# A change to a kernel

A Trainium2 kernel in raw Bass. Each change is traced through the code before it is run; then its result is given, and at the end why.

## The inputs

From the reference program:

~~~python
kernel_name = 'mk_xattn_seq_d2_seqx_r8_737aa5'
~~~

The reference program's inputs, by name, type and shape:

~~~text
x: float32 [16, 128, 256]
ctx_2048: float32 [16, 128, 256]
mask_Bx1xSxS2_ff0: float32 [16, 1, 128, 128]
L0_xattn_Wq: float32 [256, 256]
L0_xattn_bq: float32 [256]
L0_xattn_Wk: float32 [256, 64]
L0_xattn_bk: float32 [64]
L0_xattn_Wv: float32 [256, 64]
L0_xattn_bv: float32 [64]
L0_xattn_Wo: float32 [256, 256]
L0_xattn_bo: float32 [256]
L0_xattn_gamma: float32 [256]
L0_xattn_beta: float32 [256]
L1_xattn_Wq: float32 [256, 256]
L1_xattn_bq: float32 [256]
L1_xattn_Wk: float32 [256, 64]
L1_xattn_bk: float32 [64]
L1_xattn_Wv: float32 [256, 64]
L1_xattn_bv: float32 [64]
L1_xattn_Wo: float32 [256, 256]
L1_xattn_bo: float32 [256]
L1_xattn_gamma: float32 [256]
L1_xattn_beta: float32 [256]
~~~

## The kernel

This version passes the check below.

~~~python
from contextlib import ExitStack
import concourse.bass as bass
import numpy as np
from concourse import mybir
F32 = mybir.dt.float32
BF16 = mybir.dt.bfloat16
I32 = mybir.dt.int32
ALU = mybir.AluOpType
ACT = mybir.ActivationFunctionType
AX = mybir.AxisListType
P = 128
LAYERS, BATCH, L, S, D = 2, 16, 128, 128, 256
HEADS, KV, HD = 32, 8, 8
GROUP = HEADS // KV
KT = D // P
UNITS = LAYERS * BATCH
PARTS = 3
TERM_ROWS = PARTS * HD * PARTS
MAX_ROW = TERM_ROWS
STACK_ROWS = MAX_ROW + PARTS
RING, KEY_RING, PARTS_RING, CONTEXT_RING = 5, 3, 4, 8
STORES = 4
AHEAD = 3
STRIPS, PAIR = 4, 2
STRIP = 32
V_COLS = PAIR * (STRIPS * STRIP + HD)
KVD = KV * HD
SCALE = float(HD) ** -0.5
EPS = 1e-6
TWO_ONES = float(np.array([0x3F803F80], np.uint32).view(np.float32)[0])
CONTEXT_LOADS = (((0, 1), None), ((1, 3), None), ((3, 5), None), ((5, 8), None), ((8, 12), 1), ((12, 16), 4))
X_T_LOADS = (((0, 1), None), ((1, 3), None), ((3, 5), None), ((5, 9), 1), ((9, 13), 4), ((13, 16), 8))
X_LOADS = (((0, 2), 1), ((2, 5), 2), ((5, 8), 4), ((8, 12), 6), ((12, 16), 9))
ROWS_PHASE, W_O_PHASE, LATER_W_PHASE = 0, 2, 9
K_SLOT, V_SLOT = 5, 3
KV_PLAN = {t: ((2 * t + 3, 2, 2), (2 * t + 4, 5, 5)) for t in range(3)}
K_PLAN = {(t, slot): b for t, plan in KV_PLAN.items() for b, slot, _ in plan}
V_PLAN = {(t, slot): b for t, plan in KV_PLAN.items() for b, _, slot in plan}
for n, late in enumerate(range(9, BATCH)):
    K_PLAN[3 + 3 * (n // 2) + n % 2, K_SLOT] = late
    V_PLAN[4 + 3 * (n // 2) + n % 2, V_SLOT] = late
O_BANK_PHASES = 2
CLEARED = (0, 8, 12, 16)
CLEAR_STEPS = 1 + LAYERS * PAIR
LAST_PHASE = UNITS + 4
def live(u):
    return 0 <= u < UNITS
def first_layer(u):
    return 0 <= u < BATCH
def need(engine, sem, count):
    if count > 0:
        engine.wait_ge(sem, count)
def group_of(loads, b):
    return next(n for n, ((low, high), _) in enumerate(loads) if low <= b < high)
def q_reads(u):
    return max(4 * u - 2, 0)
def keys_of(t):
    return [K_PLAN[t, slot] for slot in range(KV) if (t, slot) in K_PLAN]
def projected(plan, t, slot):
    return AHEAD + sum((at, s) < (t, slot) for at, s in plan)
def cross_attention(nc, x, x_t, c_t, mask, w_q, w_kv, w_o, b_q, b_k, b_v, rows, out):
    with ExitStack() as ctx:
        def sb(name, shape, dt):
            return ctx.enter_context(nc.sbuf_tensor(name, shape, dt))
        def sem(name):
            return ctx.enter_context(nc.semaphore(name))
        q_scratch = nc.dram_tensor("q_scratch", (UNITS, PARTS, P, KT * L), BF16).ap()
        k_scratch = nc.dram_tensor("k_scratch", (BATCH, PARTS, LAYERS, HD, KV * S), BF16).ap()
        x_sb = sb("x_sb", [P, BATCH, D], F32)
        xT_sb = sb("xT_sb", [P, BATCH, KT, L], F32)
        cT_sb = sb("cT_sb", [P, CONTEXT_RING, KT, S], F32)
        mask_sb = sb("mask_sb", [P, BATCH, S], F32)
        wq_sb = sb("wq_sb", [P, LAYERS, KT, D], F32)
        wkv_sb = sb("wkv_sb", [P, KT, 2, LAYERS * KVD], F32)
        wo_sb = sb("wo_sb", [P, LAYERS, KT, D], F32)
        bq_sb = sb("bq_sb", [P, LAYERS, KT], F32)
        bq_scaled = sb("bq_scaled", [P, LAYERS, KT], F32)
        bk_sb = sb("bk_sb", [LAYERS * KVD, 1], F32)
        bv_sb = sb("bv_sb", [P, LAYERS, KVD], F32)
        rows_sb = sb("rows_sb", [P, LAYERS, 3, D], F32)
        identf = sb("identf", [P, P], F32)
        qT = sb("qT", [P, 2, KT * L], F32)
        kT = sb("kT", [P, KEY_RING, S], F32)
        q_rest = sb("q_rest", [P, KT * L], F32)
        k_rest = sb("k_rest", [P, S], F32)
        head_q_rest = sb("head_q_rest", [P, L], F32)
        head_k_rest = sb("head_k_rest", [P, S], F32)
        q_parts = sb("q_parts", [P, 2, PARTS, KT * L], BF16)
        k_parts = sb("k_parts", [P, PARTS_RING, PARTS, S], BF16)
        q_stack = sb("q_stack", [P, RING, HEADS, L], BF16)
        k_stack = sb("k_stack", [P, RING, KV, S], BF16)
        row_max = sb("row_max", [P, 2, HEADS], F32)
        max_neg = sb("max_neg", [PARTS * HEADS, L], F32)
        max_rest = sb("max_rest", [HEADS, L], F32)
        max_parts = sb("max_parts", [PARTS * HEADS, 2, L], BF16)
        v_ones = sb("v_ones", [P, LAYERS, BATCH, V_COLS], F32)
        probs = sb("probs", [P, 2, KV, GROUP * L], F32)
        oT_sb = sb("oT_sb", [P, GROUP * L], F32)
        recip = sb("recip", [P, 16, PAIR], F32)
        attn = sb("attn", [P, D], F32)
        attnT = sb("attnT", [P, KT, L], F32)
        x_bo = sb("x_bo", [P, 2, D], F32)
        z = sb("z", [P, D], F32)
        stats = sb("stats", [P, 6], F32)
        mean_var = sb("mean_var", [P, 2], F32)
        var_eps = sb("var_eps", [P, 1], F32)
        minus_half = sb("minus_half", [P, 1], F32)
        rstd = sb("rstd", [P, 1], F32)
        normed = sb("normed", [P, D], F32)
        scaled = sb("scaled", [P, D], F32)
        mask_top = sb("mask_top", [P, 2], F32)
        mask_any = sb("mask_any", [P, 2], F32)
        mask_most = sb("mask_most", [P, 1], F32)
        no_mask_flag = sb("no_mask_flag", [P, 1], I32)
        def bank(name):
            return ctx.enter_context(nc.psum_tensor(name, [P, 512], F32))
        s_bank = [bank("s_bank0"), bank("s_bank1")]
        t_bank = [bank("t_bank0"), bank("t_bank1")]
        oT_bank = bank("oT_bank")
        o_bank = bank("o_bank")
        qk_bank = bank("qk_bank")
        misc_bank = bank("misc_bank")
        weights_loaded = sem("weights_loaded")
        kv_weights_loaded = sem("kv_weights_loaded")
        biases_loaded = sem("biases_loaded")
        bv_loaded = sem("bv_loaded")
        rows_loaded = sem("rows_loaded")
        wo_loaded = sem("wo_loaded")
        later_weights_loaded = sem("later_weights_loaded")
        context_loaded = [sem(f"context_loaded{n}") for n in range(len(CONTEXT_LOADS))]
        x_t_loaded = [sem(f"x_t_loaded{n}") for n in range(len(X_T_LOADS))]
        x_loaded = [sem(f"x_loaded{n}") for n in range(len(X_LOADS))]
        mask_loaded = [sem("mask_loaded0"), sem("mask_loaded1")]
        ident_step = sem("ident_step")
        k_padded = sem("k_padded")
        v_padded = sem("v_padded")
        v_padded_later = sem("v_padded_later")
        bias_scaled = sem("bias_scaled")
        mask_step = sem("mask_step")
        mask_reduced = sem("mask_reduced")
        flag_ready = sem("flag_ready")
        q_projected = sem("q_projected")
        k_projected = sem("k_projected")
        v_projected = sem("v_projected")
        q_read = sem("q_read")
        k_read = sem("k_read")
        v_ready = sem("v_ready")
        head_q_split = sem("head_q_split")
        head_k_split = sem("head_k_split")
        q_split = sem("q_split")
        k_split = sem("k_split")
        q_stored = [sem("q_stored0"), sem("q_stored1")]
        k_stored = [sem(f"k_stored{n}") for n in range(STORES)]
        q_loaded = sem("q_loaded")
        k_loaded = sem("k_loaded")
        scores_ready = sem("scores_ready")
        max_done = sem("max_done")
        maxT_ready = sem("maxT_ready")
        max_negated = sem("max_negated")
        max_split = sem("max_split")
        max_loaded = sem("max_loaded")
        scoresT_ready = sem("scoresT_ready")
        exp_done = sem("exp_done")
        oT_ready = sem("oT_ready")
        oT_copied = sem("oT_copied")
        o_ready = sem("o_ready")
        recip_done = sem("recip_done")
        o_normed = sem("o_normed")
        attnT_ready = sem("attnT_ready")
        attnT_copied = sem("attnT_copied")
        proj_ready = sem("proj_ready")
        x_bo_ready = sem("x_bo_ready")
        norm_step = sem("norm_step")
        rstd_step = sem("rstd_step")
        affine_step = sem("affine_step")
        yT_ready = sem("yT_ready")
        yT_copied = sem("yT_copied")
        y_left = sem("y_left")
        NORM_STEPS = 4
        SPLIT_STEPS = 3
        MAX_STEPS = 4
        def wait_k_split(engine, b):
            if b == 0:
                engine.wait_ge(head_k_split, SPLIT_STEPS)
            else:
                engine.wait_ge(k_split, SPLIT_STEPS * b)
        def load_keys(engine, u):
            b, layer = u % BATCH, u // BATCH
            if layer == 0:
                engine.wait_ge(k_stored[b % STORES], 16 * (b // STORES + 1))
            if u == 0:
                engine.wait_ge(k_padded, 1)
            need(engine, k_loaded, 16 * PARTS * u)
            for part in range(PARTS):
                engine.dma_start(k_stack[part * HD * PARTS:(part + 1) * HD * PARTS, u % RING].rearrange("p h s -> p (h s)"),
                                 k_scratch[b, :, layer].rearrange("c d n -> d c n")).then_inc(k_loaded, 16)
        block = ctx.enter_context(nc.Block())
        @block.sync
        def _(sp):
            def load_context(n):
                (low, high), _ = CONTEXT_LOADS[n]
                first = low % CONTEXT_RING
                need(sp, k_projected, high - CONTEXT_RING)
                need(sp, v_projected, high - CONTEXT_RING)
                sp.dma_start(cT_sb[:, first:first + high - low], c_t.rearrange("p (b k) l -> p b k l", b=BATCH)[:, low:high]
                             ).then_inc(context_loaded[n], 16)
            def load_x_t(n):
                (low, high), _ = X_T_LOADS[n]
                sp.dma_start(xT_sb[:, low:high], x_t.rearrange("p (b k) l -> p b k l", b=BATCH)[:, low:high]
                             ).then_inc(x_t_loaded[n], 16)
            def load_x(n):
                (low, high), _ = X_LOADS[n]
                sp.dma_start(x_sb[:, low:high], x[low:high].rearrange("b l d -> l b d")).then_inc(x_loaded[n], 16)
            def store_q(u):
                if u == 0:
                    sp.wait_ge(head_q_split, 2 + SPLIT_STEPS)
                sp.wait_ge(q_split, SPLIT_STEPS * (u + 1))
                sp.dma_start(q_scratch[u].rearrange("a p n -> p a n"), q_parts[:, u % 2]).then_inc(q_stored[u % 2], 16)
            def store_k(b):
                wait_k_split(sp, b)
                need(sp, k_stored[b % STORES], 16 * (b // STORES))
                sp.dma_start(k_scratch[b].rearrange("c a d (h s) -> (a d h) c s", h=KV), k_parts[:, b % PARTS_RING]
                             ).then_inc(k_stored[b % STORES], 16)
            def load_q(u):
                need(sp, scoresT_ready, KV * (u - RING + 1))
                sp.wait_ge(q_stored[u % 2], 16 * (u // 2 + 1))
                need(sp, q_loaded, 16 * u)
                sp.dma_start(q_stack[0:TERM_ROWS, u % RING].rearrange("p h l -> p (h l)"),
                             q_scratch[u].rearrange("a (d h) n -> (a d) (h n)", d=HD).unsqueeze(1)
                             .broadcast_to([PARTS * HD, PARTS, HEADS * L])).then_inc(q_loaded, 16)
            def load_max(u):
                sp.wait_ge(max_split, MAX_STEPS * (u + 1))
                need(sp, max_loaded, 16 * u)
                sp.dma_start(q_stack[MAX_ROW:STACK_ROWS, u % RING],
                             max_parts[:, u % 2].rearrange("p (o l) -> p o l", o=1)).then_inc(max_loaded, 16)
            def head():
                sp.dma_start(wq_sb[:, 0], w_q[0].rearrange("(k p) n -> p k n", p=P)).then_inc(weights_loaded, 16)
                load_x_t(0)
                sp.dma_start(wkv_sb[:].rearrange("p k a n -> p k (a n)"),
                             w_kv.rearrange("(k p) n -> p k n", p=P)).then_inc(kv_weights_loaded, 16)
                load_context(0)
                store_q(0)
                store_k(0)
                load_x_t(1)
                load_context(1)
                load_q(0)
                sp.dma_start(bv_sb[:].rearrange("p a n -> p (a n)"), b_v.partition_broadcast(P)).then_inc(bv_loaded, 16)
                load_x_t(2)
                load_context(2)
                store_q(1)
                store_k(1)
                load_q(1)
                load_context(3)
                store_q(2)
                store_k(2)
            def phase(t):
                if live(t - 1):
                    load_max(t - 1)
                if live(t + 2):
                    load_q(t + 2)
                    load_keys(sp, t + 2)
                for n, (_, at) in enumerate(CONTEXT_LOADS):
                    if at == t:
                        load_context(n)
                for n, (_, at) in enumerate(X_T_LOADS):
                    if at == t:
                        load_x_t(n)
                u = t - 5
                if live(u) and not first_layer(u):
                    sp.wait_ge(affine_step, 2 * (u + 1))
                    sp.dma_start(out[u - BATCH], x_sb[:, u - BATCH]).then_inc(y_left, 16)
                if t == ROWS_PHASE:
                    sp.dma_start(rows_sb[:].rearrange("p a r n -> p (a r n)"),
                                 rows.partition_broadcast(P)).then_inc(rows_loaded, 16)
                for n, (_, at) in enumerate(X_LOADS):
                    if at == t:
                        load_x(n)
                if t == W_O_PHASE:
                    sp.dma_start(wo_sb[:, 0], w_o[0].rearrange("(k p) n -> p k n", p=P)).then_inc(wo_loaded, 16)
                if t == LATER_W_PHASE:
                    sp.dma_start(wq_sb[:, 1], w_q[1].rearrange("(k p) n -> p k n", p=P)).then_inc(later_weights_loaded, 16)
                    sp.dma_start(wo_sb[:, 1], w_o[1].rearrange("(k p) n -> p k n", p=P)).then_inc(later_weights_loaded, 16)
                if live(t + AHEAD):
                    store_q(t + AHEAD)
                for b in keys_of(t):
                    store_k(b)
            head()
            for t in range(LAST_PHASE + 1):
                phase(t)
            sp.wait_ge(y_left, 16 * BATCH)
            for n in range(STORES):
                sp.wait_ge(k_stored[n], 16 * BATCH // STORES)
            for n in range(2):
                sp.wait_ge(q_stored[n], 16 * UNITS // 2)
        @block.gpsimd
        def _(pool):
            def split(f, rest, parts, step, done):
                need(pool, step, done)
                nc.gpsimd.tensor_tensor(rest, f, parts[0], ALU.subtract).then_inc(step, 1)
                nc.gpsimd.tensor_tensor(parts[1], f, parts[0], ALU.subtract).then_inc(step, 1)
                pool.wait_ge(step, done + 2)
                nc.gpsimd.tensor_tensor(parts[2], rest, parts[1], ALU.subtract).then_inc(step, 1)
            def split_q(u):
                pool.wait_ge(q_read, q_reads(u + 1))
                n = L if u == 0 else KT * L
                split(qT[:, u % 2, 0:n], q_rest[:, 0:n], [q_parts[:, u % 2, a, 0:n] for a in range(PARTS)],
                      q_split, SPLIT_STEPS * u)
            def split_k(b):
                pool.wait_ge(k_read, 2 * (b + 1))
                split(kT[:, b % KEY_RING], k_rest[:], [k_parts[:, b % PARTS_RING, a] for a in range(PARTS)],
                      k_split, SPLIT_STEPS * (b - 1))
            def split_max(u):
                parts, done = max_parts[:, u % 2], MAX_STEPS * u
                pool.wait_ge(max_negated, u + 1)
                need(pool, max_loaded, 16 * (u - 1))
                nc.gpsimd.tensor_copy(parts, max_neg[:]).then_inc(max_split, 1)
                pool.wait_ge(max_split, done + 1)
                nc.gpsimd.tensor_tensor(max_rest[:], max_neg[0:HEADS], parts[0:HEADS], ALU.subtract).then_inc(max_split, 1)
                pool.wait_ge(max_split, done + 2)
                nc.gpsimd.tensor_tensor(parts[0:2 * HEADS], max_neg[0:2 * HEADS], parts[0:2 * HEADS], ALU.subtract
                                        ).then_inc(max_split, 1)
                pool.wait_ge(max_split, done + 3)
                nc.gpsimd.tensor_tensor(parts[0:HEADS], max_rest[:], parts[0:HEADS], ALU.subtract).then_inc(max_split, 1)
            def add_bias(u):
                layer, b = u // BATCH, u % BATCH
                if u == 0:
                    pool.wait_ge(rows_loaded, 16)
                if layer == 0:
                    pool.wait_ge(x_loaded[group_of(X_LOADS, b)], 16)
                else:
                    pool.wait_ge(affine_step, 2 * (b + 1))
                need(pool, norm_step, NORM_STEPS * (u - 2) + 1)
                nc.gpsimd.tensor_tensor(x_bo[:, u % 2], x_sb[:, b], rows_sb[:, layer, 0], ALU.add).then_inc(x_bo_ready, 1)
            def inverse_deviation(u):
                pool.wait_ge(norm_step, NORM_STEPS * u + 3)
                nc.gpsimd.tensor_scalar(var_eps[:], mean_var[:, 1:2], EPS, None, ALU.add).then_inc(rstd_step, 1)
                pool.wait_ge(rstd_step, 2 * u + 1)
                nc.gpsimd.tensor_tensor(rstd[:], var_eps[:], minus_half[:], ALU.pow).then_inc(rstd_step, 1)
            def affine(u):
                layer, b = u // BATCH, u % BATCH
                pool.wait_ge(norm_step, NORM_STEPS * (u + 1))
                nc.gpsimd.tensor_tensor(scaled[:], normed[:], rows_sb[:, layer, 1], ALU.mult).then_inc(affine_step, 1)
                pool.wait_ge(affine_step, 2 * u + 1)
                pool.wait_ge(x_bo_ready, u + 1)
                nc.gpsimd.tensor_tensor(x_sb[:, b], scaled[:], rows_sb[:, layer, 2], ALU.add).then_inc(affine_step, 1)
            def clear_values(n):
                low, high = CLEARED[n + 1:n + 3]
                nc.gpsimd.memset(v_ones[:, :, low:high], 0.0).then_inc(v_padded_later, 1)
                pool.wait_ge(v_padded_later, n * CLEAR_STEPS + 1)
                for layer in range(LAYERS):
                    for a in range(PAIR):
                        first = a * STRIPS * STRIP + PAIR * HD + a
                        nc.gpsimd.memset(v_ones[:, layer, low:high, first:first + 3 * STRIP + 1:STRIP], 1.0
                                         ).then_inc(v_padded_later, 1)
            def head():
                nc.gpsimd.memset(identf[:], 0.0).then_inc(ident_step, 1)
                nc.gpsimd.memset(minus_half[:], -0.5)
                pool.wait_ge(ident_step, 1)
                nc.gpsimd.affine_select(out=identf[:], in_=identf[:], compare_op=ALU.not_equal, fill=1.0, base=0,
                                        pattern=[[-1, P]], channel_multiplier=1).then_inc(ident_step, 1)
                clear_values(0)
                clear_values(1)
                split_q(0)
                pool.wait_ge(mask_step, 2)
                nc.gpsimd.partition_all_reduce(mask_any[:], mask_top[:], P, bass.bass_isa.ReduceOp.max
                                               ).then_inc(mask_reduced, 1)
                for u in range(1, AHEAD):
                    split_q(u)
                    split_k(u)
            def phase(t):
                if live(t - 5):
                    affine(t - 5)
                if live(t - 1):
                    split_max(t - 1)
                if live(t - 4):
                    inverse_deviation(t - 4)
                if live(t - 3):
                    add_bias(t - 3)
                if live(t + AHEAD):
                    split_q(t + AHEAD)
                for b in keys_of(t):
                    split_k(b)
            head()
            for t in range(LAST_PHASE + 1):
                phase(t)
        @block.scalar
        def _(act):
            def exp(u, kv):
                act.wait_ge(scoresT_ready, KV * u + kv + 1)
                if kv == 0:
                    need(act, oT_ready, u - 1)
                nc.scalar.activation(probs[:, u % 2, kv], t_bank[kv % 2][:], ACT.Exp).then_inc(exp_done, 1)
            def read_q(u, k, bank):
                layer = u // BATCH
                act.wait_ge(q_projected, 1 if u == 0 else 2 * (u + 1))
                if k == 0 and u >= 2:
                    act.wait_ge(q_split, SPLIT_STEPS * (u - 1))
                    act.wait_ge(q_stored[u % 2], 16 * (u // 2))
                    if u == 2:
                        act.wait_ge(head_q_split, 2 + SPLIT_STEPS)
                for q in (qT[:, u % 2, k * L:(k + 1) * L], q_parts[:, u % 2, 0, k * L:(k + 1) * L]):
                    nc.scalar.activation(q, bank[:, k * L:(k + 1) * L], ACT.Identity,
                                         bias=bq_scaled[:, layer, k:k + 1], scale=SCALE).then_inc(q_read, 1)
            def read_k(b, source):
                act.wait_ge(k_projected, b + 1)
                if b >= KEY_RING:
                    wait_k_split(act, b - KEY_RING)
                if b >= PARTS_RING:
                    act.wait_ge(k_stored[b % STORES], 16 * ((b - PARTS_RING) // STORES + 1))
                for k in (kT[:, b % KEY_RING], k_parts[:, b % PARTS_RING, 0]):
                    nc.scalar.activation(k, source[:, 0:S], ACT.Identity, bias=bk_sb[:, 0:1]).then_inc(k_read, 1)
            def copy_oT(u):
                act.wait_ge(oT_ready, u + 1)
                need(act, o_ready, u)
                nc.scalar.activation(oT_sb[:], oT_bank[:], ACT.Copy).then_inc(oT_copied, 1)
            def copy_attnT(u):
                act.wait_ge(attnT_ready, u + 1)
                need(act, proj_ready, u)
                nc.scalar.activation(attnT[:], o_bank[:, 0:D].rearrange("p (k l) -> p k l", k=KT),
                                     ACT.Copy).then_inc(attnT_copied, 1)
            def copy_yT(u):
                act.wait_ge(yT_ready, u + 1)
                nc.scalar.activation(xT_sb[:, u], qk_bank[:, 0:D].rearrange("p (k l) -> p k l", k=KT),
                                     ACT.Copy).then_inc(yT_copied, 1)
            def head():
                act.dma_start(bq_sb[:], b_q).then_inc(biases_loaded, 16)
                act.dma_start(bk_sb[:], b_k).then_inc(biases_loaded, 16)
                act.wait_ge(biases_loaded, 32)
                nc.scalar.activation(bq_scaled[:], bq_sb[:], ACT.Copy, scale=SCALE).then_inc(bias_scaled, 1)
                for n in range(2):
                    low, high = n * BATCH // 2, (n + 1) * BATCH // 2
                    act.dma_start(mask_sb[:, low:high], mask[low:high].rearrange("b o l s -> l (b o) s")
                                  ).then_inc(mask_loaded[n], 16)
                act.wait_ge(bias_scaled, 1)
                read_q(0, 0, t_bank[0])
                read_k(0, qk_bank)
                load_keys(act, 0)
                read_q(1, 0, o_bank)
                read_q(1, 1, o_bank)
                read_k(1, oT_bank)
                read_q(2, 0, qk_bank)
                read_q(2, 1, qk_bank)
                read_k(2, t_bank[0])
                load_keys(act, 1)
            def phase(t):
                def slot(kv):
                    if live(t - 2):
                        exp(t - 2, kv)
                    if kv == 1 and first_layer(t - 6):
                        copy_yT(t - 6)
                    if kv == 2 and live(t - 3):
                        copy_oT(t - 3)
                    if kv in (4, 5) and live(t + AHEAD):
                        read_q(t + AHEAD, kv - 4, qk_bank)
                    if kv == 6 and live(t - 3):
                        copy_attnT(t - 3)
                    if t <= O_BANK_PHASES:
                        if (t, kv) in K_PLAN:
                            read_k(K_PLAN[t, kv], o_bank)
                    elif kv == KV - 1 and (t, K_SLOT) in K_PLAN:
                        read_k(K_PLAN[t, K_SLOT], misc_bank)
                for kv in range(KV):
                    slot(kv)
            head()
            for t in range(LAST_PHASE + 1):
                phase(t)
        @block.vector
        def _(dve):
            def maximum(u, kv):
                dve.wait_ge(scores_ready, KV * u + kv + 1)
                if kv == 0:
                    need(dve, maxT_ready, u - 1)
                nc.vector.tensor_reduce(row_max[:, u % 2, GROUP * kv:GROUP * (kv + 1)],
                                        s_bank[kv % 2][:].rearrange("p (g s) -> p g s", g=GROUP),
                                        AX.X, ALU.max).then_inc(max_done, 1)
            def negate_max(u):
                dve.wait_ge(maxT_ready, u + 1)
                need(dve, max_split, MAX_STEPS * u)
                nc.vector.tensor_scalar(max_neg[:], misc_bank[0:PARTS * HEADS, 0:L], -1.0, None,
                                        ALU.mult).then_inc(max_negated, 1)
            def normalise(u):
                o = o_bank[:].rearrange("p (n c) -> p n c", c=STRIP)
                dve.wait_ge(o_ready, u + 1)
                nc.vector.reciprocal(recip[:], o[:, :, PAIR * HD:PAIR * (HD + 1)]).then_inc(recip_done, 1)
                dve.wait_ge(recip_done, u + 1)
                need(dve, attnT_ready, u)
                nc.vector.tensor_tensor(attn[:].rearrange("p (n a d) -> p n a d", a=PAIR, d=HD),
                                        o[:, :, 0:PAIR * HD].rearrange("p n (a d) -> p n a d", a=PAIR),
                                        recip[:].unsqueeze(3).broadcast_to([P, 16, PAIR, HD]),
                                        ALU.mult).then_inc(o_normed, 1)
            def add_input(u):
                dve.wait_ge(proj_ready, u + 1)
                dve.wait_ge(x_bo_ready, u + 1)
                need(dve, norm_step, NORM_STEPS * u)
                nc.vector.tensor_tensor(z[:], o_bank[:, 0:D], x_bo[:, u % 2], ALU.add).then_inc(norm_step, 1)
            def moments(u):
                done = NORM_STEPS * u
                dve.wait_ge(norm_step, done + 1)
                nc.vector.bn_stats(stats[:], z[:]).then_inc(norm_step, 1)
                dve.wait_ge(norm_step, done + 2)
                nc.vector.bn_aggr(mean_var[:], stats[:]).then_inc(norm_step, 1)
            def standardise(u):
                dve.wait_ge(rstd_step, 2 * (u + 1))
                need(dve, affine_step, 2 * u - 1)
                nc.vector.tensor_scalar(normed[:], z[:], mean_var[:, 0:1], rstd[:, 0:1],
                                        ALU.subtract, ALU.mult).then_inc(norm_step, 1)
            def values(b, source):
                dve.wait_ge(v_projected, b + 1)
                for n in range(2):
                    if b == CLEARED[n + 1]:
                        dve.wait_ge(v_padded_later, (n + 1) * CLEAR_STEPS)
                for layer in range(LAYERS):
                    to = v_ones[:, layer, b].rearrange("p (a x) -> p a x", a=PAIR)[:, :, 0:STRIPS * STRIP]
                    nc.vector.tensor_tensor(
                        to.rearrange("p a (j c) -> p a j c", c=STRIP)[:, :, :, 0:HD],
                        source[:, layer * KVD:(layer + 1) * KVD].rearrange("p (a j d) -> p a j d", a=PAIR, d=HD),
                        bv_sb[:, layer].rearrange("p (a j d) -> p a j d", a=PAIR, d=HD),
                        ALU.add).then_inc(v_ready, 1)
            def clear_values():
                nc.vector.memset(v_ones[:, :, CLEARED[0]:CLEARED[1]], 0.0).then_inc(v_padded, 1)
                dve.wait_ge(v_padded, 1)
                for layer in range(LAYERS):
                    for a in range(PAIR):
                        first = a * STRIPS * STRIP + PAIR * HD + a
                        nc.vector.memset(v_ones[:, layer, CLEARED[0]:CLEARED[1], first:first + 3 * STRIP + 1:STRIP], 1.0
                                         ).then_inc(v_padded, 1)
            def head_query():
                q = qT[:, 0, L:2 * L]
                parts = [q_parts[:, 0, a, L:2 * L] for a in range(PARTS)]
                dve.wait_ge(bias_scaled, 1)
                dve.wait_ge(q_projected, 2)
                nc.vector.tensor_scalar(q, t_bank[1][:, L:2 * L], SCALE, bq_scaled[:, 0, 1:2],
                                        ALU.mult, ALU.add).then_inc(head_q_split, 1)
                dve.wait_ge(head_q_split, 1)
                nc.vector.tensor_copy(parts[0], q).then_inc(head_q_split, 1)
                dve.wait_ge(head_q_split, 2)
                nc.vector.tensor_tensor(head_q_rest[:], q, parts[0], ALU.subtract).then_inc(head_q_split, 1)
                nc.vector.tensor_tensor(parts[1], q, parts[0], ALU.subtract).then_inc(head_q_split, 1)
                dve.wait_ge(head_q_split, 4)
                nc.vector.tensor_tensor(parts[2], head_q_rest[:], parts[1], ALU.subtract).then_inc(head_q_split, 1)
            def head_key():
                parts = [k_parts[:, 0, a] for a in range(PARTS)]
                dve.wait_ge(k_read, 2)
                nc.vector.tensor_tensor(head_k_rest[:], kT[:, 0], parts[0], ALU.subtract).then_inc(head_k_split, 1)
                nc.vector.tensor_tensor(parts[1], kT[:, 0], parts[0], ALU.subtract).then_inc(head_k_split, 1)
                dve.wait_ge(head_k_split, 2)
                nc.vector.tensor_tensor(parts[2], head_k_rest[:], parts[1], ALU.subtract).then_inc(head_k_split, 1)
            def head():
                clear_values()
                head_query()
                head_key()
                nc.vector.memset(k_stack[64:96].rearrange("p r h l -> p (r h l)").bitcast(F32), TWO_ONES
                                 ).then_inc(k_padded, 1)
                dve.wait_ge(bv_loaded, 16)
                dve.wait_ge(v_padded, CLEAR_STEPS)
                values(0, misc_bank)
                for n in range(2):
                    dve.wait_ge(mask_loaded[n], 16)
                    nc.vector.tensor_reduce(mask_top[:, n:n + 1], mask_sb[:, n * BATCH // 2:(n + 1) * BATCH // 2],
                                            AX.XY, ALU.max, apply_absolute_value=True).then_inc(mask_step, 1)
                values(1, s_bank[1])
                values(2, t_bank[1])
                dve.wait_ge(mask_reduced, 1)
                nc.vector.tensor_tensor(mask_most[:], mask_any[:, 0:1], mask_any[:, 1:2], ALU.max).then_inc(mask_step, 1)
                dve.wait_ge(mask_step, 3)
                nc.vector.tensor_scalar(no_mask_flag[:], mask_most[:], 0.0, None, ALU.is_equal).then_inc(flag_ready, 1)
            def phase(t):
                def slot(kv):
                    if kv == 5 and live(t - 3):
                        normalise(t - 3)
                    if live(t):
                        maximum(t, kv)
                    if kv == 1 and live(t - 1):
                        negate_max(t - 1)
                    if kv == 1 and live(t - 4):
                        add_input(t - 4)
                    if kv == 2 and live(t - 4):
                        moments(t - 4)
                    if kv == 6 and live(t - 4):
                        standardise(t - 4)
                    if (t, kv - 1) in V_PLAN:
                        values(V_PLAN[t, kv - 1], misc_bank)
                for kv in range(KV):
                    slot(kv)
            head()
            for t in range(LAST_PHASE + 1):
                phase(t)
        @block.tensor
        def _(pe):
            def scores(u, kv, masked):
                n, r = KV * u + kv, u % RING
                if kv == 0:
                    pe.wait_ge(q_loaded, 16 * (u + 1))
                    pe.wait_ge(k_loaded, 16 * PARTS * (u + 1))
                if n == 1:
                    pe.wait_ge(v_ready, 2 * LAYERS)
                need(pe, max_done, n - 1)
                for g in range(GROUP):
                    mm = nc.tensor.matmul(s_bank[kv % 2][:, g * S:(g + 1) * S],
                                          q_stack[0:TERM_ROWS, r, GROUP * kv + g], k_stack[0:TERM_ROWS, r, kv],
                                          start=(g == 0), stop=(g == GROUP - 1 and not masked), skip_group_check=True)
                if masked:
                    mm = nc.tensor.matmul(s_bank[kv % 2][:].rearrange("p (g s) -> p g s", g=GROUP), identf[:],
                                          mask_sb[:, u % BATCH].unsqueeze(1).broadcast_to([P, GROUP, S]),
                                          start=False, stop=True, skip_group_check=True)
                mm.then_inc(scores_ready, 1)
            def scoresT(u, kv, masked):
                n, r = KV * u + kv, u % RING
                if kv == 0:
                    pe.wait_ge(max_loaded, 16 * (u + 1))
                if n == 0:
                    pe.wait_ge(k_read, 6)
                if n == 1:
                    pe.wait_ge(v_ready, 3 * LAYERS)
                need(pe, exp_done, n - 1)
                mm = nc.tensor.matmul(t_bank[kv % 2][:], k_stack[0:STACK_ROWS, r, kv],
                                      q_stack[0:STACK_ROWS, r, GROUP * kv:GROUP * (kv + 1)],
                                      start=True, stop=not masked)
                if masked:
                    mm = nc.tensor.matmul(t_bank[kv % 2][:].rearrange("p (g l) -> p g l", g=GROUP),
                                          mask_sb[:, u % BATCH], identf[:].unsqueeze(1).broadcast_to([P, GROUP, L]),
                                          start=False, stop=True)
                mm.then_inc(scoresT_ready, 1)
            def query(u, n, bank, first):
                layer, b = u // BATCH, u % BATCH
                for k in range(KT):
                    mm = nc.tensor.matmul(bank[:, n * L:(n + 1) * L], wq_sb[:, layer, k, n * P:(n + 1) * P],
                                          xT_sb[:, b, k], start=(first and k == 0), stop=(k == KT - 1),
                                          skip_group_check=True)
                mm.then_inc(q_projected, 1)
            def key(b, bank):
                for k in range(KT):
                    mm = nc.tensor.matmul(bank[:, 0:S], wkv_sb[:, k, 0], cT_sb[:, b % CONTEXT_RING, k],
                                          start=(k == 0), stop=(k == KT - 1))
                mm.then_inc(k_projected, 1)
            def value(b, bank):
                for k in range(KT):
                    mm = nc.tensor.matmul(bank[:, 0:LAYERS * KVD], cT_sb[:, b % CONTEXT_RING, k], wkv_sb[:, k, 1],
                                          start=(k == 0), stop=(k == KT - 1))
                mm.then_inc(v_projected, 1)
            def project_q(u, n):
                layer, b = u // BATCH, u % BATCH
                if n == 0:
                    pe.wait_ge(q_read, q_reads(u))
                    need(pe, yT_copied, min(u - 8, BATCH))
                    if u == BATCH:
                        pe.wait_ge(later_weights_loaded, 32)
                    if layer == 0:
                        pe.wait_ge(x_t_loaded[group_of(X_T_LOADS, b)], 16)
                    else:
                        pe.wait_ge(yT_copied, b + 1)
                query(u, n, qk_bank, n == 0)
            def project_k(b, t):
                pe.wait_ge(context_loaded[group_of(CONTEXT_LOADS, b)], 16)
                pe.wait_ge(k_read, 2 * b)
                if t <= O_BANK_PHASES:
                    pe.wait_ge(q_read, q_reads(2))
                    key(b, o_bank)
                else:
                    pe.wait_ge(max_negated, t)
                    pe.wait_ge(v_ready, LAYERS * projected(V_PLAN, t, K_SLOT))
                    key(b, misc_bank)
            def project_v(b, t, slot):
                need(pe, max_negated, t)
                if t > O_BANK_PHASES:
                    pe.wait_ge(k_read, 2 * projected(K_PLAN, t, slot))
                pe.wait_ge(v_ready, LAYERS * b)
                value(b, misc_bank)
            def transpose_max(u):
                pe.wait_ge(max_done, KV * (u + 1))
                need(pe, max_negated, u)
                pe.wait_ge(k_read, 2 * projected(K_PLAN, u + 1, 0))
                pe.wait_ge(v_ready, LAYERS * projected(V_PLAN, u + 1, 0))
                for a in range(PARTS):
                    mm = nc.tensor.matmul(misc_bank[a * HEADS:(a + 1) * HEADS, 0:L], row_max[:, u % 2], identf[:],
                                          start=True, stop=True)
                mm.then_inc(maxT_ready, 1)
            def probs_v(u, a):
                pe.wait_ge(exp_done, KV * u + STRIPS * (a + 1))
                if a == 0:
                    need(pe, oT_copied, u)
                    if u == 0:
                        pe.wait_ge(k_read, 4)
                    if first_layer(u):
                        pe.wait_ge(v_ready, LAYERS * (u + 1))
                for j in range(STRIPS):
                    kv = a * STRIPS + j
                    mm = nc.tensor.matmul(oT_bank[STRIP * j:STRIP * (j + 1)],
                                          v_ones[:, u // BATCH, u % BATCH, kv * STRIP:(kv + 1) * STRIP],
                                          probs[:, u % 2, kv], start=(a == 0), stop=(a == PAIR - 1))
                if a == PAIR - 1:
                    mm.then_inc(oT_ready, 1)
            def transpose_o(u):
                pe.wait_ge(oT_copied, u + 1)
                need(pe, norm_step, NORM_STEPS * (u - 1) + 1)
                pe.wait_ge(k_read, 2 * projected(K_PLAN, O_BANK_PHASES + 1, 0))
                for g in range(GROUP):
                    mm = nc.tensor.transpose(o_bank[:, g * P:(g + 1) * P], oT_sb[:, g * L:(g + 1) * L], identf[:])
                mm.then_inc(o_ready, 1)
            def transpose_attn(u):
                pe.wait_ge(o_normed, u + 1)
                for k in range(KT):
                    mm = nc.tensor.transpose(o_bank[:, k * L:(k + 1) * L], attn[:, k * P:(k + 1) * P], identf[:])
                mm.then_inc(attnT_ready, 1)
            def project_out(u):
                pe.wait_ge(attnT_copied, u + 1)
                if u == 0:
                    pe.wait_ge(wo_loaded, 16)
                for k in range(KT):
                    mm = nc.tensor.matmul(o_bank[:, 0:D], attnT[:, k], wo_sb[:, u // BATCH, k],
                                          start=(k == 0), stop=(k == KT - 1))
                mm.then_inc(proj_ready, 1)
            def transpose_y(u):
                pe.wait_ge(affine_step, 2 * (u + 1))
                pe.wait_ge(q_read, q_reads(u + 9))
                for k in range(KT):
                    mm = nc.tensor.transpose(qk_bank[:, k * L:(k + 1) * L], x_sb[:, u, k * P:(k + 1) * P], identf[:])
                mm.then_inc(yT_ready, 1)
            def head():
                pe.wait_ge(weights_loaded, 16)
                pe.wait_ge(x_t_loaded[0], 16)
                for n in range(KT):
                    query(0, n, t_bank[n], True)
                pe.wait_ge(kv_weights_loaded, 16)
                pe.wait_ge(context_loaded[0], 16)
                key(0, qk_bank)
                value(0, misc_bank)
                pe.wait_ge(x_t_loaded[1], 16)
                for n in range(KT):
                    query(1, n, o_bank, n == 0)
                pe.wait_ge(context_loaded[1], 16)
                key(1, oT_bank)
                value(1, s_bank[1])
                pe.wait_ge(k_read, 2)
                for n in range(KT):
                    query(2, n, qk_bank, n == 0)
                pe.wait_ge(q_read, 2)
                key(2, t_bank[0])
                pe.wait_ge(head_q_split, 1)
                value(2, t_bank[1])
            def phase(t, masked):
                def slot(kv):
                    if live(t):
                        scores(t, kv, masked)
                    if live(t - 2):
                        scoresT(t - 2, kv, masked)
                    if (t, kv) in K_PLAN:
                        project_k(K_PLAN[t, kv], t)
                    if (t, kv) in V_PLAN:
                        project_v(V_PLAN[t, kv], t, kv)
                slot(0)
                if first_layer(t - 6):
                    transpose_y(t - 6)
                if live(t - 4):
                    project_out(t - 4)
                slot(1)
                if live(t - 1):
                    transpose_max(t - 1)
                if live(t - 3):
                    probs_v(t - 3, 1)
                slot(2)
                if live(t + AHEAD):
                    project_q(t + AHEAD, 0)
                slot(3)
                if live(t + AHEAD):
                    project_q(t + AHEAD, 1)
                slot(4)
                if live(t - 3):
                    transpose_o(t - 3)
                slot(5)
                slot(6)
                if live(t - 2):
                    probs_v(t - 2, 0)
                if live(t - 3):
                    transpose_attn(t - 3)
                slot(7)
            head()
            pe.wait_ge(ident_step, 2)
            pe.wait_ge(flag_ready, 1)
            no_mask = pe.value_load(no_mask_flag[0:1, 0:1])
            with pe.If(no_mask):
                for t in range(LAST_PHASE + 1):
                    phase(t, False)
            with pe.Else():
                for t in range(LAST_PHASE + 1):
                    phase(t, True)
def kernel(**inputs):
    import concourse.bacc as bacc
    from concourse.bass_utils import run_bass_kernel_spmd
    def both(name):
        return [np.asarray(inputs[f"L{n}_xattn_{name}"]) for n in range(LAYERS)]
    q_order = np.arange(D).reshape(HEADS // 2, 2, HD).transpose(1, 2, 0).reshape(-1)
    k_order = np.arange(KVD).reshape(KV, HD).T.reshape(-1)
    o_order = np.arange(D).reshape(PAIR, STRIPS, GROUP, HD).transpose(2, 1, 0, 3).reshape(-1)
    x, context = np.asarray(inputs["x"]), np.asarray(inputs["ctx_2048"])
    def features_first(a):
        return a.reshape(BATCH, L, KT, P).transpose(3, 0, 2, 1).reshape(P, BATCH * KT, L)
    arrays = {
        "x": x,
        "x_t": features_first(x),
        "c_t": features_first(context),
        "mask": np.asarray(inputs["mask_Bx1xSxS2_ff0"]),
        "w_q": np.stack([w[:, q_order] for w in both("Wq")]),
        "w_kv": np.concatenate([w[:, k_order] for w in both("Wk")] + both("Wv"), axis=1),
        "w_o": np.stack([w[o_order] for w in both("Wo")]),
        "b_q": np.stack([b[q_order].reshape(KT, P) for b in both("bq")]).transpose(2, 0, 1),
        "b_k": np.concatenate([b[k_order] for b in both("bk")])[:, None],
        "b_v": np.concatenate(both("bv")),
        "rows": np.stack([np.concatenate(r) for r in zip(both("bo"), both("gamma"), both("beta"))]).reshape(-1),
    }
    nc = bacc.Bacc("TRN2", target_bir_lowering=False, num_devices=1)
    arrays = {name: np.ascontiguousarray(a) for name, a in arrays.items()}
    args = [nc.dram_tensor(name, a.shape, mybir.dt.from_np(a.dtype), kind="ExternalInput").ap()
            for name, a in arrays.items()]
    result = nc.dram_tensor("result", (BATCH, L, D), F32, kind="ExternalOutput").ap()
    cross_attention(nc, *args, result)
    done = run_bass_kernel_spmd(nc, [arrays], core_ids=[0])
    return done.results[0]["result"]
~~~

## The check

Each version is built for the chip and then run in the instruction-level simulator with its race detector on. The run must end, and the outputs must be finite and agree with the reference within bounds. A version can fail by a data race, a semaphore race, a deadlock, NaN or inf, wrong values, a read of memory that it has not written, or a refusal by the build. The simulator fills memory that was never written with NaN and refuses most reads of bytes that still belong to an earlier tile.

## Change 1, to the kernel above

~~~diff
--- before.py
+++ after.py
@@ -243,8 +243,8 @@
                 store_k(0)
                 load_x_t(1)
                 load_context(1)
+                sp.dma_start(bv_sb[:].rearrange("p a n -> p (a n)"), b_v.partition_broadcast(P)).then_inc(bv_loaded, 16)
                 load_q(0)
-                sp.dma_start(bv_sb[:].rearrange("p a n -> p (a n)"), b_v.partition_broadcast(P)).then_inc(bv_loaded, 16)
                 load_x_t(2)
                 load_context(2)
                 store_q(1)
@@ -504,7 +504,8 @@
                 need(dve, affine_step, 2 * u - 1)
                 nc.vector.tensor_scalar(normed[:], z[:], mean_var[:, 0:1], rstd[:, 0:1],
                                         ALU.subtract, ALU.mult).then_inc(norm_step, 1)
-            def values(b, source):
+            def values(b, place):
+                first = place * LAYERS * KVD
                 dve.wait_ge(v_projected, b + 1)
                 for n in range(2):
                     if b == CLEARED[n + 1]:
@@ -513,7 +514,8 @@
                     to = v_ones[:, layer, b].rearrange("p (a x) -> p a x", a=PAIR)[:, :, 0:STRIPS * STRIP]
                     nc.vector.tensor_tensor(
                         to.rearrange("p a (j c) -> p a j c", c=STRIP)[:, :, :, 0:HD],
-                        source[:, layer * KVD:(layer + 1) * KVD].rearrange("p (a j d) -> p a j d", a=PAIR, d=HD),
+                        misc_bank[:, first + layer * KVD:first + (layer + 1) * KVD]
+                        .rearrange("p (a j d) -> p a j d", a=PAIR, d=HD),
                         bv_sb[:, layer].rearrange("p (a j d) -> p a j d", a=PAIR, d=HD),
                         ALU.add).then_inc(v_ready, 1)
             def clear_values():
@@ -551,19 +553,18 @@
                 head_key()
                 nc.vector.memset(k_stack[64:96].rearrange("p r h l -> p (r h l)").bitcast(F32), TWO_ONES
                                  ).then_inc(k_padded, 1)
-                dve.wait_ge(bv_loaded, 16)
-                dve.wait_ge(v_padded, CLEAR_STEPS)
-                values(0, misc_bank)
                 for n in range(2):
                     dve.wait_ge(mask_loaded[n], 16)
                     nc.vector.tensor_reduce(mask_top[:, n:n + 1], mask_sb[:, n * BATCH // 2:(n + 1) * BATCH // 2],
                                             AX.XY, ALU.max, apply_absolute_value=True).then_inc(mask_step, 1)
-                values(1, s_bank[1])
-                values(2, t_bank[1])
                 dve.wait_ge(mask_reduced, 1)
                 nc.vector.tensor_tensor(mask_most[:], mask_any[:, 0:1], mask_any[:, 1:2], ALU.max).then_inc(mask_step, 1)
                 dve.wait_ge(mask_step, 3)
                 nc.vector.tensor_scalar(no_mask_flag[:], mask_most[:], 0.0, None, ALU.is_equal).then_inc(flag_ready, 1)
+                dve.wait_ge(bv_loaded, 16)
+                dve.wait_ge(v_padded, CLEAR_STEPS)
+                for b in range(AHEAD):
+                    values(b, b)
             def phase(t):
                 def slot(kv):
                     if kv == 5 and live(t - 3):
@@ -579,7 +580,7 @@
                     if kv == 6 and live(t - 4):
                         standardise(t - 4)
                     if (t, kv - 1) in V_PLAN:
-                        values(V_PLAN[t, kv - 1], misc_bank)
+                        values(V_PLAN[t, kv - 1], 0)
                 for kv in range(KV):
                     slot(kv)
             head()
@@ -592,8 +593,6 @@
                 if kv == 0:
                     pe.wait_ge(q_loaded, 16 * (u + 1))
                     pe.wait_ge(k_loaded, 16 * PARTS * (u + 1))
-                if n == 1:
-                    pe.wait_ge(v_ready, 2 * LAYERS)
                 need(pe, max_done, n - 1)
                 for g in range(GROUP):
                     mm = nc.tensor.matmul(s_bank[kv % 2][:, g * S:(g + 1) * S],
@@ -611,7 +610,7 @@
                 if n == 0:
                     pe.wait_ge(k_read, 6)
                 if n == 1:
-                    pe.wait_ge(v_ready, 3 * LAYERS)
+                    pe.wait_ge(head_q_split, 1)
                 need(pe, exp_done, n - 1)
                 mm = nc.tensor.matmul(t_bank[kv % 2][:], k_stack[0:STACK_ROWS, r, kv],
                                       q_stack[0:STACK_ROWS, r, GROUP * kv:GROUP * (kv + 1)],
@@ -633,10 +632,12 @@
                     mm = nc.tensor.matmul(bank[:, 0:S], wkv_sb[:, k, 0], cT_sb[:, b % CONTEXT_RING, k],
                                           start=(k == 0), stop=(k == KT - 1))
                 mm.then_inc(k_projected, 1)
-            def value(b, bank):
+            def value(b, place):
+                width = LAYERS * KVD
                 for k in range(KT):
-                    mm = nc.tensor.matmul(bank[:, 0:LAYERS * KVD], cT_sb[:, b % CONTEXT_RING, k], wkv_sb[:, k, 1],
-                                          start=(k == 0), stop=(k == KT - 1))
+                    mm = nc.tensor.matmul(misc_bank[:, place * width:(place + 1) * width], cT_sb[:, b % CONTEXT_RING, k],
+                                          wkv_sb[:, k, 1], start=(k == 0 and place == 0), stop=(k == KT - 1),
+                                          skip_group_check=True)
                 mm.then_inc(v_projected, 1)
             def project_q(u, n):
                 layer, b = u // BATCH, u % BATCH
@@ -665,7 +666,7 @@
                 if t > O_BANK_PHASES:
                     pe.wait_ge(k_read, 2 * projected(K_PLAN, t, slot))
                 pe.wait_ge(v_ready, LAYERS * b)
-                value(b, misc_bank)
+                value(b, 0)
             def transpose_max(u):
                 pe.wait_ge(max_done, KV * (u + 1))
                 need(pe, max_negated, u)
@@ -724,20 +725,19 @@
                 pe.wait_ge(kv_weights_loaded, 16)
                 pe.wait_ge(context_loaded[0], 16)
                 key(0, qk_bank)
-                value(0, misc_bank)
+                value(0, 0)
                 pe.wait_ge(x_t_loaded[1], 16)
                 for n in range(KT):
                     query(1, n, o_bank, n == 0)
                 pe.wait_ge(context_loaded[1], 16)
                 key(1, oT_bank)
-                value(1, s_bank[1])
+                value(1, 1)
                 pe.wait_ge(k_read, 2)
                 for n in range(KT):
                     query(2, n, qk_bank, n == 0)
                 pe.wait_ge(q_read, 2)
                 key(2, t_bank[0])
-                pe.wait_ge(head_q_split, 1)
-                value(2, t_bank[1])
+                value(2, 2)
             def phase(t, masked):
                 def slot(kv):
                     if live(t):
~~~

### Trace

1. Hunks in order.
 - SP head: the `bv_sb` DMA (`bv_loaded`) moves one place earlier, ahead of `load_q(0)`.
 - `values(b, place)` reads `misc_bank` at columns `place*128 + layer*64`.
 - DVE head: the mask work and `flag_ready` come first, then `values(0,0)`, `values(1,1)`, `values(2,2)`. `s_bank[1]` and `t_bank[1]` no longer hold values.
 - DVE phase: `values(..., 0)`.
 - `scores`: the n==1 wait on `v_ready` is dropped.
 - `scoresT`: the n==1 wait becomes `head_q_split >= 1`.
 - `value(b, place)` writes `misc_bank` columns 128*place on, with `start` only for place 0 and k 0.
 - `project_v` uses place 0.
 - PE head: places 0, 1 and 2; the `head_q_split` wait is dropped.

2. Moved DMA. Could SP stall? Ahead of it come `store_q(0)`, `store_k(0)`, `load_x_t(1)` and `load_context(1)`. The first two wait on `head_q_split` 5, `q_split` 3 and `head_k_split` 3. DVE raises the head ones in `head_query` and `head_key`, before it waits on `bv_loaded`. Pool raises `q_split` after `q_read` 2. There is no cycle.

3. Shapes. `LAYERS*KVD` = 128. The places take columns 0:128, 128:256 and 256:384, all inside the 512 fp32 of one bank. For layer 1, place 2, the read is 320:384, 64 columns, rearranged to (2,4,8), which matches `bv_sb` and the target. Each instruction has one PSUM input and one SBUF input on DVE, and its output is in SBUF, so the operands are legal.

4. Written bits. `value(0,0)` with k=0 has `start=True`; the Trainium skill's PSUM page says this clears the bits of the whole 2 KiB bank in the written quadrants. M is 128 (S), so all four quadrants are covered. `value(1,1)` with k=0 and no start finds clear bits on columns 128:256 and overwrites; k=1 adds. `value(2,2)` does the same on 256:384. PE finishes matmuls in program order, so the clear comes before both. Between them the PE head writes only `o_bank`, `oT_bank`, `qk_bank` and `t_bank[0]`. The arithmetic is right, and `skip_group_check=True` covers the open form.

5. Next writers of `misc_bank`. `V_PLAN[0,2]` is 3, so `project_v(3,0,2)` waits `v_ready >= 6`, raised by the three head `values`, two each. `V_PLAN[0,5]` is 4 and waits for 8, raised by DVE at slot 3 or after of phase 0. `transpose_max(0)` in phase 1 waits `v_ready >= 2*projected(V_PLAN,1,0)` = 2*(3+2) = 10. No later start clears or overwrites an unread place.
 A middle trip: t=4 holds `V_PLAN[4,3]` = 9, with waits `max_negated >= 4` and `v_ready >= 18`, unchanged. The last, b=15 at t=13, uses place 0 the same way.

6. Dropped wait in `scores`. `s_bank[1]` formerly held `value(1)`. Who touches it now before n=1? Nobody: the first write is `scores(0,1)` and the first read is `maximum(0,1)` after `scores_ready` 2. At n=2 `max_done >= 1` guards bank 0. This wait is no longer needed for that bank.

7. `scoresT` n==1 writes `t_bank[1]`. Its earlier contents come from `query(0,1)`, read only by `head_query`, whose first instruction raises `head_q_split` to 1. The later instructions there read `qT` or what was made from it, not `t_bank[1]`. So the new wait orders exactly the right read. `t_bank[0]` still has `k_read >= 6` at n==0.

8. Deadlock in the head. DVE now waits on `mask_reduced` before any `values`. Pool reaches the reduce after `split_q(0)`, which needs `q_read` 2, and `mask_step` 2, which DVE gives. PE waits on `flag_ready` after its head, and its head needs `k_read` 2 and `q_read` 2 from ACT. No instruction in that chain needs `v_ready`. `mask_step` reaches 3 before the flag is made. ACT's `read_k(2)` itself waits only for `k_projected` 3. The chain ends.
 In phase 0 DVE runs its `values` first, then `maximum(0,0)`; PE's `scores(0,2)` waits on `max_done` 1. That delays but does not block.

9. Uninitialised reads. `v_ones[...,0:8]` is cleared by DVE, with `v_padded >= 5` waited before `values(0,0)`. `bv_sb` is covered by `bv_loaded >= 16`. The 1-columns are raised by the same semaphore. `probs_v(0,0)` waits `v_ready >= 2`. These are closed.

10. Head reads against head writes in one bank. PE writes in the order `value(0,0)`, then `value(1,1)`, then `value(2,2)`, all into `misc_bank`, all partitions. DVE's `values(0,0)` has only `dve.wait_ge(v_projected, b + 1)`, here 1. Can it read columns 0:128 while PE writes 128:256?
 Every wait ahead of it on DVE has to be followed. `q_projected` 2 is met by `query(0)`. `k_read` 2 needs `read_k(0)`, hence `key(0)`. `mask_loaded` comes from ACT DMAs that wait only on biases. `mask_reduced` needs pool past `split_q(0)`, hence `q_read` 2. `bv_loaded` needs SP past `store_k(0)`, and `load_context(1)` there is only issued. None of them needs `v_projected` 2, `k_projected` 2 or `q_projected` 4.

11. The other direction: does PE wait for DVE before `value(1,1)`? It waits on `x_t_loaded[1]`, `context_loaded[1]` and, before `value(2,2)`, `k_read` 2 and `q_read` 2. There is no `v_ready` wait. So `value(1,1)` and `value(2,2)` are unordered with `values(0,0)`, and `value(2,2)` with `values(1,1)`, which waits only for 2. The columns are disjoint, but the bank and quadrants are the same.

12. Does disjointness save it? The Trainium skill's PSUM page says two engines on the same bank and quadrant collide even at disjoint columns, with an error and wrong data for the reader. Before the change the three values lay in three banks, and `head_q_split >= 1` stood before `value(2, t_bank[1])`, where head query and value also used disjoint columns.
 By likely timing DVE arrives late: two 1024-element reduces and pool's all-reduce stand ahead, so a real overlap may not occur. Semaphores promise nothing, however, and a late `context_loaded[1]` leaves the accesses side by side. Whether the checker judges by ordering at bank level or by actual overlap is not shown.

13. Weighing. Numbers, bits, waits on later phases and liveness all close. The one fault found is `values(0,0)` and `values(1,1)` reading `misc_bank` with no order against the PE writes of places 1 and 2. If it is judged by order, the first report should be a PSUM bank conflict in the head; if only by byte overlap or by time, the version should pass with correct values. The forecast leans to the conflict, with real doubt.

Verdict before the run: it fails with a data race (chance of passing: 42 in 100).

### Result

The version failed with a data race.

~~~text
PsumBankConflict: PSUM bank conflict (core 0): DVE READ(misc_bank) and the earlier PE WRITE(misc_bank) both use PSUM bank 7, partitions 0-31, and nothing orders them: the earlier instruction is PE instruction #16 and engine DVE is only synchronized with PE instructions through #8.
Prior Instruction I-3909 :  PE Matmult out=[dt.float32@misc_bank_set+128:[[512, 128], [1, 128]]] in=[dt.float32@wkv_sb_set+384:[[512, 128], [1, 128]], dt.float32@cT_sb_set+384:[[2048, 128], [1, 128]]] start_tensor_calc=False stop_tensor_calc=True tile_size=(128, 128) tile_position=(0, 0)  update:S[v_projected]++1
Current Instruction I-2691 : DVE TensorTensor wait:S[v_projected]>=1 out=[dt.float32@v_ones_set:[[8704, 128], [136, 2], [32, 4], [1, 8]]] in=[dt.float32@misc_bank_set:[[512, 128], [1, 64]], dt.float32@bv_sb_set:[[128, 128], [1, 64]]] op=AluOpType.add  update:S[v_ready]++1
~~~

## Trying a fix

Steps 10 to 12 found it: DVE's `values(0, 0)`, waiting `v_projected` >= 1, is ordered through PE #8; #16, `value(1, 1)` at `misc_bank` +128, is unordered in bank 7. Every head read must wait for all three values; waiting in `values` keeps PE's head free of `v_ready`.

~~~diff
--- before.py
+++ after.py
@@ -507,5 +507,5 @@
             def values(b, place):
                 first = place * LAYERS * KVD
-                dve.wait_ge(v_projected, b + 1)
+                dve.wait_ge(v_projected, max(b + 1, AHEAD))
                 for n in range(2):
                     if b == CLEARED[n + 1]:
~~~

Head reads now follow PE's third value, and the next `misc_bank` write waits for `v_ready` 6, so both directions are ordered; that also places the fourth `v_projected` increment after these waits. From b = 3 the count is unchanged. The new risk is a stall, but PE's head needs neither `v_ready` nor `flag_ready`. A second conflict hidden behind the first stays possible, though the bank uses followed in the trace close. Chance of passing: 91 in 100.

The patched version passed the check.

The run confirms that the wait for three values orders the head's reads of `misc_bank` after PE's writes, with no stall and no second fault behind it; the patched version was not run on a chip. It cures the fault and keeps the packing. Given up is the overlap of the first two `values` with the rest of PE's head. The `bv_sb` move was not tested alone.

## Why change 1 failed

The Trainium skill's PSUM page gives the deciding rule: accesses by two engines must be kept apart per bank and quadrant, even at disjoint columns. Before the change, three separate banks protected the head's reads, so `b + 1` sufficed. When the accesses overlap in time, a chip raises `PSUM_COLLISION` and mostly gives the reader wrong data; whether they do in this kernel was not measured.

The trace in hindsight. The forecast was right, though only by a narrow margin. Steps 10 and 11 decided it: they followed the waits on both engines, and they hold.

Step 12 left one question open, "Whether the checker judges by ordering at bank level or by actual overlap is not shown". The message settles it with "nothing orders them", for one bank and two ranges of columns that do not meet.

The pass of the patched version agrees with steps 4 to 9 on written bits, later waits and liveness in the simulator. The second pair of step 11, `value(2,2)` against `values(1,1)`, is ordered there too. One sentence of step 8 misplaces an instruction: the `values` that DVE runs before `maximum(0,0)` stand in its head, not in phase 0. The conclusion of that step is not touched.

To carry over. When a change packs results from separate PSUM banks into disjoint columns of one bank, check that each access by another engine is ordered against every matmul into the same bank and quadrants, not only the matmuls on its own columns.
